# A change to a kernel

A Trainium2 kernel in raw Bass. Each change is traced through the code before it is run; then its result is given, and at the end why.

## The inputs

The reference program's inputs, by name, type and shape:

~~~text
x: float32 [6250, 64]
src: int32 [200000]
dst: int32 [200000]
edge_attr_64: float32 [200000, 64]
edge_weight: float32 [200000]
L0_gnn_weights: float32 [5]
L0_gnn_Wgcn: float32 [64, 64]
L0_gnn_bgcn: float32 [64]
L0_gnn_Wsage_s: float32 [64, 64]
L0_gnn_Wsage_n: float32 [64, 64]
L0_gnn_bsage: float32 [64]
L0_gnn_gin_eps: float32 []
L0_gnn_Wgin: float32 [64, 64]
L0_gnn_bgin: float32 [64]
L0_gnn_Wgc1: float32 [64, 64]
L0_gnn_Wgc2: float32 [64, 64]
L0_gnn_bgc: float32 [64]
L0_gnn_Wedge: float32 [64, 64]
L0_gnn_bedge: float32 [64]
~~~

## The kernel

This version passes the check below. Parts that the changes do not touch are left out, as marked.

~~~python
from contextlib import ExitStack
import concourse.bass as bass
import numpy as np
from concourse import mybir
F32 = mybir.dt.float32
BF16 = mybir.dt.bfloat16
I32 = mybir.dt.int32
U32 = mybir.dt.uint32
ALU = mybir.AluOpType
ACT = mybir.ActivationFunctionType
AX = mybir.AxisListType
P = 128
N, D = 6250, 64
E = 200000
TILES = 8
CHUNK = P * TILES
CHUNKS = -(-E // CHUNK)
LAST_START = E - CHUNK
LAST_OLD = (CHUNKS - 1) * CHUNK - LAST_START
UNROLL = 4
STEPS = CHUNKS // UNROLL
EARLY = 20
LATE = CHUNKS - EARLY
LATE_STEPS = LATE // UNROLL
WINDOW = 48
WINDOWS = -(-N // WINDOW)
NT = -(-N // P)
NPAD = P * NT
# ... lines 29 to 40 stand in the diff
    with ctx:
        def sb(name, shape, dt=F32):
            return ctx.enter_context(nc.sbuf_tensor(name, shape, dt))
        def pb(name, shape):
            return ctx.enter_context(nc.psum_tensor(name, shape, F32))
        def sem(name):
            return ctx.enter_context(nc.semaphore(name))
        table = nc.dram_tensor("node_table", [NPAD, TROW], F32, kind="Internal").ap()
        LOW, HIGH = P, CHUNKS - P
        groups = ((0, P), (1, HIGH))
        sums = sb("sums", [P, 2, SUMS])
# ... lines 52 to 55 left out
        row_w = area[:, 4 * CHUNK:6 * CHUNK].rearrange("p (g e) -> p g e", g=2)
        attr = sb("attr", [P, UNROLL, TILES, D])
        FEATS, HOTS = UNROLL * TILES * BLOCK, UNROLL * TILES * 3 * WINDOW
        ring = sb("ring", [P, FEATS + HOTS])
        feat = ring[:, 0:FEATS].rearrange("p (u j b) -> p u j b", u=UNROLL, b=BLOCK)
# ... lines 61 to 66 stand in the diff
        unfit = sb("unfit", [P, 2])
        unfit_any = sb("unfit_any", [P, 1])
        fits = sb("fits", [P, 1])
        base = sb("base", [P, 2])
        base_row = sb("base_row", [1, CHUNKS], I32)
        passes = sb("passes", [1, 1], I32)
        e_src = sb("e_src", [P, CHUNKS + UNROLL, TILES], U32)
        e_dst = sb("e_dst", [P, CHUNKS, TILES])
        e_win = sb("e_win", [P, CHUNKS, TILES], BF16)
# ... lines 76 to 101 stand in the diff
        inv_count = sb("inv_count", [P, NT])
        table_sb = sb("table_sb", [P, NT, TROW])
        idx = sb("idx", [P, UNROLL, TILES], U32)
        wroot = sb("wroot", [P, UNROLL, TILES])
# ... lines 106 to 109 left out
        sizes = (2 * TILES * D, TILES * D, TILES * 3 * WINDOW, CHUNK, TILES * NT)
        ends = np.cumsum(sizes).tolist()
        early = sb("early", [P, ends[-1]])
        feat_e, attr_e, hot_e, high_e, low_e = (early[:, b - n:b] for b, n in zip(ends, sizes))
# ... lines 114 to 120 stand in the diff
        eps_sb = sb("eps_sb", [P, 1])
        eps_ln = sb("eps_ln", [P, 1])
        gin_scale = sb("gin_scale", [P, 1])
        W_node = sb("W_node", [D + 1, D])
        W_sum = sb("W_sum", [P, D])
        W_pair = sb("W_pair", [P, 2, D])
        h_node = parts_h[:, :].rearrange("p (t d) -> p t d", d=D)
        h = ring[:, 0:NT * D].rearrange("p (t d) -> p t d", d=D)
        h_tmp = ring[:, NT * D:(NT + 4 * GROUP) * D].rearrange("p (k t d) -> p k t d", k=4, d=D)
        squares = attr_flat[:, 0:2 * GROUP * D].rearrange("p (s t d) -> p s t d", s=2, d=D)
        mean = sb("mean", [P, NT])
# ... lines 132 to 146 stand in the diff
        dve_chain, pass_step = sem("dve_chain"), sem("pass_step")
        pool_chain = sem("pool_chain")
        unfit_ready, unfit_counted = sem("unfit_ready"), sem("unfit_counted")
# ... lines 150 to 162 stand in the diff
        attr_loaded = [sem(f"attr_loaded{u}") for u in range(UNROLL)]
        hot_made, wroot_ready, hots_ready = sem("hot_made"), sem("wroot_ready"), sem("hots_ready")
        summed_in = sem("summed_in")
        relu_ready = sem("relu_ready")
        chunk_product = sem("chunk_product")
        early_idx_loaded, early_gathered = sem("early_idx_loaded"), sem("early_gathered")
        src_all_loaded, attr_e_loaded = sem("src_all_loaded"), sem("attr_e_loaded")
        distance_ready, high_ready = sem("distance_ready"), sem("high_ready")
        roots_product, early_chain, early_copied = sem("roots_product"), sem("early_chain"), sem("early_copied")
        early_summed, early_hots_ready = sem("early_summed"), sem("early_hots_ready")
        early_relu_ready, early_product, early_added = sem("early_relu_ready"), sem("early_product"), sem("early_added")
        added = sem("added")
        weights_mixed = sem("weights_mixed")
        out_product, out_taken = sem("out_product"), sem("out_taken")
        centred, squared, var_ready, root_ready = sem("centred"), sem("squared"), sem("var_ready"), sem("root_ready")
        out_ready, stored = sem("out_ready"), sem("stored")
# ... lines 179 to 187 stand in the diff
            return flip_ps[(q - 1) % 2].rearrange("p (j c) -> p j c", j=4)[:, :, 0:n]
        def first_windows(eng, c, n):
            return nc.values_load_multi_w_load_instructions(
                base_row[0:1, bass.ds(c, n)], engines=(eng.engine,), min_val=0, max_val=N - 1,
                skip_runtime_bounds_check_because="destinations are nodes")[1]
        def window_at(first, v):
            return nc.s_assert_within(first + v * WINDOW, 0, NPAD,
                                      skip_runtime_bounds_check_because="first is 0 in all passes but the first")
# ... lines 196 to 205 left out
        ROWS_LOADED = 4 * 16
        def node_rows(t, rows):
# ... lines 208 to 210 left out
            rest = N - full * NT
            return ((v[0:cut], rows[0:cut]), (v[cut:full], rows[cut:full]),
                    (t[full * NT:N, :].rearrange("(p t) d -> p t d", p=1), rows[full:full + 1, 0:rest]))
        X_LOADED = 3 * 16
        @block.sync
        def _(sp):
            sp.dma_start(early_idx.bitcast(I32), src[0:EARLY * CHUNK].rearrange(
                "(c p j) -> p c j", p=P, j=TILES)).then_inc(early_idx_loaded, 16)
            load_rows(sp, dst, raw_dst, dst_loaded)
            load_rows(sp, src, raw_src, src_loaded)
# ... lines 221 to 232 stand in the diff
            sp.wait_ge(base_stored, 1)
            n_pass = sp.value_load(passes[0:1, 0:1], min_val=1, max_val=WINDOWS)
            with sp.Fori(0, n_pass) as v:
                def load_attributes(i, u):
                    start = (i * UNROLL + u + EARLY) * CHUNK
                    if u == UNROLL - 1:
                        start = nc.s_assert_within(
                            start - (i // (LATE_STEPS - 1)) * ((CHUNKS - 1) * CHUNK - LAST_START), min_val=0,
                            max_val=LAST_START, skip_runtime_bounds_check_because="the last chunk is moved back")
                    sp.wait_ge(relu_ready, v * LATE + i * UNROLL + u + 1)
                    sp.dma_start(attr[:, u, :, :].rearrange("p j d -> p (j d)"),
                                 edge_attr[bass.ds(start, CHUNK), :].rearrange(
                                     "(p j) d -> p (j d)", p=P)).then_inc(attr_loaded[u], 16)
                with sp.Fori(0, EARLY) as i:
# ... lines 247 to 253 stand in the diff
                            sp.wait_ge(early_relu_ready, v * EARLY + i + 1)
                            sp.dma_start(attr_e.rearrange("p j d -> p (j d)"),
                                         edge_attr[bass.ds(i * CHUNK, CHUNK), :].rearrange(
                                             "(p j) d -> p (j d)", p=P)).then_inc(attr_e_loaded, 16)
# ... lines 258 to 260 left out
            full, rest = N // NT, N % NT
# ... lines 262 to 275 left out
        def _(pool):
            nc.gpsimd.memset(ident[:], 0.0).then_inc(pool_chain, 1)
            nc.gpsimd.memset(row_far[:], 0.0).then_inc(pool_chain, 1)
            nc.gpsimd.memset(ones[:], 1.0).then_inc(consts, 1)
            pool.wait_ge(pool_chain, 2)
            nc.gpsimd.affine_select(out=ident[:], in_=ident[:], compare_op=ALU.not_equal, fill=1.0, base=0,
                                    pattern=[[-1, P]], channel_multiplier=1).then_inc(consts, 1)
            nc.gpsimd.affine_select(out=row_far[:, 0:LAST_OLD], in_=row_far[:, 0:LAST_OLD], compare_op=ALU.not_equal,
                                    fill=FAR, base=-(HIGH - 1), pattern=[[0, LAST_OLD]],
# ... lines 285 to 292 stand in the diff
                    nc.gpsimd.indirect_dma_start(
                        out=early_x[:, c, j], out_offset=None, in_=x,
                        in_offset=bass.IndirectOffsetOnAxis(ap=early_idx[:, c, j:j + 1], axis=0),
                    ).then_inc(early_gathered, 16)
                if c == 0:
                    nc.gpsimd.iota(root_part[:, NT:NT + 1], [[0, 1]], base=0, channel_multiplier=1,
                                   allow_small_or_imprecise_dtypes=True).then_inc(consts, 1)
                    nc.gpsimd.iota(minus_mid[:], [[0, 1]], base=-(NT // 2), channel_multiplier=-NT,
                                   allow_small_or_imprecise_dtypes=True).then_inc(consts, 1)
                    nc.gpsimd.memset(table_sb[:, :, D:TROW], 0.0).then_inc(pad_x, 1)
# ... lines 303 to 306 left out
            n_pass = pool.value_load(passes[0:1, 0:1], min_val=1, max_val=WINDOWS)
# ... lines 308 to 320 left out
        def _(act):
            load_rows(act, edge_weight, row_w, w_loaded)
            for k, W in enumerate((Wgcn, Wsage_s, Wsage_n, Wgin, Wgc1, Wgc2, Wedge)):
                for half in range(2):
                    act.dma_start(W_in[half * D:(half + 1) * D, k, :], W).then_inc(small_loaded, 16)
            for k, b in enumerate((bgcn, bsage, bgin, bgc, bedge)):
# ... lines 327 to 332 stand in the diff
                    act.wait_ge(src_loaded, ROWS_LOADED)
                    for g, n in groups:
                        nc.scalar.copy(row_src[0:n, g], raw_src[0:n, g]).then_inc(rows_ready, 1)
                for g, n in groups:
                    for half in range(TILES // 4):
# ... lines 338 to 391 stand in the diff
                            act.wait_ge(early_summed, v * EARLY + i + 1)
                            nc.scalar.activation(feat_e[:, :, 0:D], attr_e, ACT.Relu).then_inc(early_relu_ready, 1)
                with act.Fori(0, EARLY) as i:
                    act.wait_ge(src_all_loaded, (v * EARLY + i + 1) * 16)
                    nc.scalar.activation(high_e, src_all, ACT.Square, bias=minus_mid[:]).then_inc(distance_ready, 1)
                    act.wait_ge(early_product, v * EARLY + i + 1)
                    nc.scalar.copy(feat_e[:, :, D:2 * D], early_x[:, i]).then_inc(early_copied, 1)
# ... lines 399 to 404 stand in the diff
                    nc.scalar.activation(squares[:, g % 2], h[:, g * GROUP:(g + 1) * GROUP], ACT.Square).then_inc(squared, 1)
                if g > 0:
                    tiles = slice((g - 1) * GROUP, g * GROUP)
                    act.wait_ge(var_ready, g)
                    nc.scalar.activation(deg_root[:, tiles], var[:, tiles], ACT.Sqrt, bias=eps_ln[:], scale=1.0 / D
                                         ).then_inc(root_ready, 1)
        @block.vector
        def _(dve):
            chain = [0]
            def link(ins):
# ... lines 415 to 427 stand in the diff
            for g, n in groups:
                nc.vector.tensor_reduce(out=least[0:n, g:g + 1], in_=raw_dst[0:n, g], axis=AX.X, op=ALU.min)
                last = nc.vector.tensor_reduce(out=most[0:n, g:g + 1], in_=raw_dst[0:n, g], axis=AX.X, op=ALU.max)
            link(last)
            link(nc.vector.tensor_tensor(out=unfit[:], in0=most[:], in1=least[:], op=ALU.subtract))
            link(nc.vector.tensor_scalar(unfit[:], unfit[:], WINDOW - 0.5, None, ALU.is_gt))
            nc.vector.tensor_reduce(out=unfit_any[:], in_=unfit[:], axis=AX.X, op=ALU.max).then_inc(unfit_ready, 1)
# ... lines 435 to 440 left out
            nc.vector.scalar_tensor_tensor(out=row_dst[0:HIGH, 1], in0=raw_dst[0:HIGH, 1], scalar=base[0:HIGH, 1:2],
                                           in1=row_far[0:HIGH], op0=ALU.subtract, op1=ALU.add).then_inc(base_ready, 1)
            dve.wait_ge(base_flipped, 1)
            nc.vector.tensor_copy(base_row[:], misc_ps[0:1, P:P + CHUNKS]).then_inc(base_stored, 1)
            q = 0
            for g, n in groups:
                for half in range(TILES // 4):
                    q += 1
# ... lines 449 to 502 stand in the diff
            lo, hi = slice(0, D), slice(D, P)
            def scaled(to, of, by):
                return nc.vector.tensor_scalar(to, of, by, None, ALU.mult)
            def plus(to, of, by):
# ... lines 507 to 516 left out
            link(plus(W_node[D:D + 1], b_in[D:D + 1, 1], mix_sb[D:D + 1, 1:2]))
            plus(W_node[lo], W_in[lo, GC1], mix_sb[lo, 3:4])
            link(plus(W_node[D:D + 1], b_in[D:D + 1, 2], mix_sb[D:D + 1, 2:3]))
            nc.vector.tensor_tensor(out=W_node[lo], in0=W_node[lo], in1=ident[lo, 0:D], op=ALU.add)
# ... lines 521 to 536 stand in the diff
            nc.vector.tensor_copy(table_sb[:, :, D:D + 1], inv_root[:, :].unsqueeze(2)).then_inc(table_ready, 1)
            dve.wait_ge(sums_zeroed, 2)
# ... lines 539 to 545 stand in the diff
                        c = i * UNROLL + u + EARLY
                        it = v * LATE + i * UNROLL + u
                        turn = v * LATE_STEPS + i + 1
# ... lines 549 to 552 left out
                        dve.wait_ge(gathered[u], turn * (16 * TILES))
                        nc.vector.tensor_tensor(out=wroot[:, u], in0=e_w[:, c], in1=feat[:, u, :, 2 * D],
                                                op=ALU.mult).then_inc(wroot_ready, 1)
# ... lines 556 to 560 left out
                    def add(u):
# ... lines 562 to 577 left out
                    if early:
                        first, = first_windows(dve, i, 1)
# ... lines 580 to 582 left out
                def add_sums(acc, first, done):
                    to = bass.ds(window_at(first, v), WINDOW)
# ... lines 585 to 599 left out
                    def then(ins):
                        steps[0] += 1
                        ins.then_inc(early_chain, 1)
                        dve.wait_ge(early_chain, count + steps[0])
# ... lines 604 to 627 left out
            def combine(g):
                tiles, s = slice(g * GROUP, (g + 1) * GROUP), g % 2
# ... lines 630 to 642 left out
            def scale(g):
                tiles = slice(g * GROUP, (g + 1) * GROUP)
# ... lines 645 to 647 left out
            for g in range(GROUPS + 1):
                if g < GROUPS:
                    combine(g)
                if g > 0:
                    tiles = slice((g - 1) * GROUP, g * GROUP)
                    dve.wait_ge(squared, g)
                    nc.vector.tensor_reduce(out=var[:, tiles], in_=squares[:, (g - 1) % 2], axis=AX.X, op=ALU.add).then_inc(var_ready, 1)
                if g > 1:
                    scale(g - 2)
            scale(GROUPS - 1)
        @block.tensor
        def _(pe):
# ... lines 660 to 666 stand in the diff
            for g, n in groups:
                last = nc.tensor.transpose(misc_ps[0:1, P + g * P:P + g * P + n], base[0:n, g:g + 1], ident[0:n, 0:n])
            last.then_inc(base_flipped, 1)
            q = 0
            for k, rows in enumerate((row_dst, row_w, row_src)):
                if k == 1:
                    pe.wait_ge(w_loaded, ROWS_LOADED)
                for g, n in groups:
# ... lines 675 to 677 left out
                    for half in range(TILES // 4):
# ... lines 679 to 681 left out
                        elif q > DST_FLIPS + 2:
                            pe.wait_ge(flip_used, q - 2 - DST_FLIPS)
                        for j in range(4):
                            last = nc.tensor.transpose(flip_ps[(q - 1) % 2][:, j * P:j * P + n],
                                                       v[0:n, 4 * half + j], ident[0:n, 0:n])
# ... lines 687 to 729 stand in the diff
                        last = nc.tensor.matmul(to[:, 0:3 * WINDOW], features[:, j, 0:2 * D],
                                                hots[:, j].rearrange("p k n -> p (k n)"),
# ... lines 732 to 737 stand in the diff
                            last = nc.tensor.matmul(root_ps[:, j * (NT + 1):(j + 1) * (NT + 1)],
                                                    high_e[:, j:CHUNK:TILES], root_part[:, :], start=True, stop=True)
                        last.then_inc(roots_product, 1)
                    for u in range(UNROLL):
# ... lines 742 to 745 left out
                        segment_sums(acc_ps[u % 2], feat[:, u], hot[:, u]).then_inc(chunk_product, 1)
                        if early and u == 1:
                            pe.wait_ge(early_relu_ready, v * EARLY + i + 2)
                            pe.wait_ge(early_hots_ready, v * EARLY + i + 1)
                            pe.wait_ge(early_added, (v * EARLY + i + 1) * 3)
                            segment_sums(acc_e, feat_e, hot_e).then_inc(early_product, 1)
                with pe.Fori(0, EARLY) as i:
                    late_step(i, True)
                with pe.Fori(EARLY, LATE_STEPS) as i:
# ... lines 755 to 761 stand in the diff
                for k, to, W in ((0, sum_ps[g % 2], W_sum[:, :]), (1, pair_ps[g % 2], W_pair[:, :, :].rearrange("p a d -> p (a d)"))):
                    for n in range(GROUP):
                        t = g * GROUP + n
                        last = nc.tensor.matmul(to[:, n], sums[:, k, t:t + (P - 1) * NT + 1:NT], W, start=True, stop=True)
                last.then_inc(out_product, 1)
# ... lines 767 to 783 left out
~~~

## The check

Each version is built for the chip and then run in the instruction-level simulator with its race detector on. The run must end, and the outputs must be finite and agree with the reference within bounds. A version can fail by a data race, a semaphore race, a deadlock, NaN or inf, wrong values, a read of memory that it has not written, or a refusal by the build. The simulator fills memory that was never written with NaN and refuses most reads of bytes that still belong to an earlier tile.

## Change 1, to the kernel above

~~~diff
--- before.py
+++ after.py
@@ -29,12 +29,13 @@
 SUMS = NPAD + WINDOW
 TROW = D + 4
 BLOCK = D + TROW
-DEG_CHUNKS = 2
-DEG_SLOTS = 4
+BITS = WINDOW.bit_length()
+SHIFTED = NT + NT
+PAD = 1 << (BITS - 1)
 FAR = 1.0e6
 EPS = 1e-5
 GROUP = 7
-assert CHUNKS == STEPS * UNROLL and EARLY % UNROLL == 0 and EARLY <= LATE_STEPS and NT >= WINDOW and NT % GROUP == 0 and UNROLL == 2 * DEG_CHUNKS
+assert CHUNKS == STEPS * UNROLL and EARLY % UNROLL == 0 and EARLY <= LATE_STEPS and NT >= WINDOW and NT % GROUP == 0 and 2 * PAD > WINDOW
 def build(nc, x, src, dst, edge_attr, edge_weight, mix, Wgcn, bgcn, Wsage_s, Wsage_n, bsage,
           gin_eps, Wgin, bgin, Wgc1, Wgc2, bgc, Wedge, bedge, out):
     ctx = ExitStack()
@@ -61,6 +62,8 @@
         hot = ring[:, FEATS:FEATS + HOTS].rearrange("p (u j k n) -> p u j k n", u=UNROLL, k=3, n=WINDOW)
         attr_flat = attr[:, :, :, :].rearrange("p u j b -> p (u j b)")
         row_far = ring[:, SUMS + 12 * D:SUMS + 12 * D + CHUNK]
+        kept = ring[:, 0:CHUNK]
+        signs = ring[:, CHUNK:2 * CHUNK]
         row_dst = attr_flat[:, 0:2 * CHUNK].rearrange("p (g e) -> p g e", g=2)
         least = sb("least", [P, 2])
         most = sb("most", [P, 2])
@@ -76,26 +79,32 @@
         scratch = sb("scratch", [P, CHUNKS * TILES])
         e_tmp = scratch[:, :].rearrange("p (c j) -> p c j", j=TILES)
         e_w = sb("e_w", [P, CHUNKS, TILES])
-        assert NT * D * 2 == CHUNKS * TILES * 4
         parts_h = sb("parts_h", [P, NT * D])
-        w_parts = parts_h[:, :].bitcast(BF16).rearrange("p (c j k) -> p c j k", j=TILES, k=4)
         ident = sb("ident", [P, P])
         ones = sb("ones", [P, P])
         iota_b = sb("iota_b", [P, NT], BF16)
         minus_mid = sb("minus_mid", [P, 1])
         at = SUMS + 12 * D + CHUNK
-        iota_t = ring[:, at:at + WINDOW * DEG_CHUNKS * TILES // 2].bitcast(BF16).rearrange("p (n j) -> p n j", n=WINDOW)
-        at += WINDOW * DEG_CHUNKS * TILES // 2
         assert FEATS <= SUMS and at + EARLY * TILES <= FEATS + HOTS
         early_idx = ring[:, at:at + EARLY * TILES].bitcast(U32).rearrange("p (c j) -> p c j", j=TILES)
         win_off = sb("win_off", [P, 1])
         zero = sb("zero", [P, 1])
-        w_stage = sb("w_stage", [P, DEG_SLOTS, DEG_CHUNKS, TILES, 4], BF16)
-        hot_b = scratch[:, :].bitcast(BF16)[:, 0:DEG_SLOTS * WINDOW * DEG_CHUNKS * TILES].rearrange(
-            "p (s n j) -> p s n j", s=DEG_SLOTS, n=WINDOW)
-        deg_sum = ring[:, 0:SUMS]
-        deg_node = scratch[:, 0:2 * 4 * NT].rearrange("p (k t) -> p k t", t=NT)
-        deg_max = sb("deg_max", [P, NT, 2])
+        at = 2 * CHUNK
+        def piece(n):
+            nonlocal at
+            at += n
+            return ring[:, at - n:at]
+        slots, cuts, row_starts = piece(WINDOW), piece(WINDOW + 1), piece(P + 2)
+        at_least = piece(2 * (P + 2)).rearrange("p (g n) -> p g n", g=2)
+        row_hot = piece(2 * (P + 2)).rearrange("p (g n) -> p g n", g=2)
+        signed = piece(2 * (WINDOW + 1)).rearrange("p (g n) -> p g n", g=2)
+        at_node, row_no, rest, bit, bit_off = piece(2), piece(2), piece(2), piece(2 * BITS), piece(2 * BITS)
+        bit, bit_off = (t.rearrange("p (k g) -> p k g", g=2) for t in (bit, bit_off))
+        window_deg = piece(2 * 2 * 2 * (PAD + SHIFTED)).rearrange("p (s g k n) -> p s g k n", s=2, g=2, k=2)
+        unmoved = piece(2 * 2 * SHIFTED).rearrange("p (g k n) -> p g k n", g=2, k=2)
+        assert at <= SUMS
+        deg_node = scratch[:, 0:2 * NT].rearrange("p (k t) -> p k t", t=NT)
+        deg_max = sb("deg_max", [P, 2, NT])
         deg_root = sb("deg_root", [P, NT])
         root_part = sb("root_part", [P, NT + 1])
         inv_root = root_part[:, 0:NT]
@@ -114,7 +123,8 @@
         feat_e, attr_e, low_e = (t.rearrange("p (j n) -> p j n", j=TILES) for t in (feat_e, attr_e, low_e))
         hot_e = hot_e.rearrange("p (j k n) -> p j k n", j=TILES, k=3)
         src_all = high_e.bitcast(I32)
-        xT = early[0:D + 1, 0:2 * GROUP * P].rearrange("p (s c) -> p s c", s=2)
+        xT = sb("xT", [D + 1, P])
+        x_tile = sb("x_tile", [P, D])
         W_in = ring[:, SUMS:SUMS + 7 * D].rearrange("p (k d) -> p k d", d=D)
         b_in = ring[0:D + 1, SUMS + 7 * D:SUMS + 12 * D].rearrange("p (k d) -> p k d", d=D)
         mix_sb = sb("mix_sb", [P, 5])
@@ -132,15 +142,16 @@
         var = sb("var", [P, NT])
         psum = pb("psum", [P, 8 * 512])
         bank = [psum[:, k * 512:(k + 1) * 512] for k in range(8)]
-        acc_ps, flip_ps, misc_ps, node_ps, deg_ps = bank[0:2], bank[2:4], bank[4], bank[5:7], bank[0:2] + bank[5:7]
+        acc_ps, flip_ps, misc_ps, x_ps, node_ps = bank[0:2], bank[2:4], bank[4], bank[2][0:D, 0:P], bank[3][:, 0:D]
         acc_e, root_ps = bank[7], bank[4]
-        x_ps = [psum[0:D, s * 1024:s * 1024 + GROUP * P] for s in range(2)]
+        w_ps = psum[:, 0:1024], psum[:, 5 * 512:7 * 512]
+        deg_ps = bank[7][:, 0:2 * NT].rearrange("p (k t) -> p k t", t=NT)
         sum_ps = [psum[:, s * 2048:s * 2048 + GROUP * D].rearrange("p (t c) -> p t c", c=D) for s in range(2)]
         pair_ps = [psum[:, s * 2048 + 512:s * 2048 + 512 + GROUP * 2 * D].rearrange("p (t c) -> p t c", c=2 * D)
                    for s in range(2)]
         dst_loaded, src_loaded, w_loaded = sem("dst_loaded"), sem("src_loaded"), sem("w_loaded")
         far_ready, pad_x, pair_zeroed, sums_zeroed = sem("far_ready"), sem("pad_x"), sem("pair_zeroed"), sem("sums_zeroed")
-        ones_part, deg_zeroed, zero_ready = sem("ones_part"), sem("deg_zeroed"), sem("zero_ready")
+        zero_ready = sem("zero_ready")
         x_loaded, small_loaded = sem("x_loaded"), sem("small_loaded")
         consts = sem("consts")
         gathers_begun, windows_set = sem("gathers_begun"), sem("windows_set")
@@ -150,13 +161,13 @@
         base_ready, base_flipped, base_stored = sem("base_ready"), sem("base_flipped"), sem("base_stored")
         rows_ready, flipped, flip_used = sem("rows_ready"), sem("flipped"), sem("flip_used")
         dst_flip_used = sem("dst_flip_used")
-        w_high, w_split = sem("w_high"), sem("w_split")
-        w_staged, src_wrapped = sem("w_staged"), sem("src_wrapped")
-        deg_summed, deg_turned = sem("deg_summed"), sem("deg_turned")
-        hot_b_ready, deg_product, deg_added = sem("hot_b_ready"), sem("deg_product"), sem("deg_added")
+        src_wrapped, w_lifted = sem("src_wrapped"), sem("w_lifted")
+        cuts_set, signs_summed = sem("cuts_set"), sem("signs_summed")
+        deg_chain, windows_moved = sem("deg_chain"), sem("windows_moved")
+        deg_product, deg_added = sem("deg_product"), sem("deg_added")
         root_in, root_out = sem("root_in"), sem("root_out")
         table_ready, table_stored = sem("table_ready"), sem("table_stored")
-        x_flipped, x_flip_used, ones_row = sem("x_flipped"), sem("x_flip_used"), sem("ones_row")
+        tile_taken, x_flipped, x_flip_used, ones_row = sem("tile_taken"), sem("x_flipped"), sem("x_flip_used"), sem("ones_row")
         node_product, node_taken = sem("node_product"), sem("node_taken")
         staged = sem("staged")
         gathered = [sem(f"gathered{u}") for u in range(UNROLL)]
@@ -179,9 +190,10 @@
         FLIPS = 3 * 2 * (TILES // 4)
         DST_FLIPS = FLIPS // 3
         GROUPS = NT // GROUP
+        ALONE = NT - LATE_STEPS
+        def node_tile(i):
+            return ALONE + i
         block = ctx.enter_context(nc.Block())
-        flat_w, flat_tmp = e_w[:, :, :].rearrange("p c j -> p (c j)"), scratch[:, :]
-        parts = w_parts[:, :, :, :].rearrange("p c j k -> p (c j) k")
         def flip_place(t, g, n, half):
             return t[:, g * P:g * P + n, 4 * half:4 * half + 4].rearrange("p c j -> p j c")
         def flip_of(q, n):
@@ -221,12 +233,6 @@
             sp.wait_ge(pad_x, 2)
             for of, to in node_rows(x, table_sb[:, :, 0:D]):
                 sp.dma_start(to, of).then_inc(x_loaded, 16)
-            sp.wait_ge(deg_summed, 1)
-            for k in range(DEG_CHUNKS):
-                for part in range(4):
-                    row = 32 * k + part
-                    sp.dma_start(deg_node[:, 4 * k + part, :],
-                                 deg_sum[row:row + 1, 0:NPAD].rearrange("k (p t) -> k p t", t=NT)).then_inc(deg_turned, 16)
             sp.wait_ge(table_ready, 1)
             sp.dma_start(table.rearrange("(p t) d -> p (t d)", p=P),
                          table_sb[:, :, :].rearrange("p t d -> p (t d)")).then_inc(table_stored, 16)
@@ -247,7 +253,6 @@
                     for u in range(UNROLL):
                         load_attributes(i, u)
                         if u == 1:
-                            sp.wait_ge(node_taken, GROUPS)
                             sp.wait_ge(roots_product, v * EARLY + i + 1)
                             sp.dma_start(src_all, src[bass.ds(i * CHUNK, CHUNK)].rearrange("(a e) -> a e", a=1)
                                          .to_broadcast([P, CHUNK])).then_inc(src_all_loaded, 16)
@@ -285,8 +290,9 @@
                                     channel_multiplier=1).then_inc(far_ready, 1)
             nc.gpsimd.iota(iota_b[:], [[1, NT]], base=0, channel_multiplier=0,
                            allow_small_or_imprecise_dtypes=True).then_inc(consts, 1)
-            nc.gpsimd.iota(iota_t[:], [[1, WINDOW], [0, DEG_CHUNKS * TILES]], base=0, channel_multiplier=0,
-                           allow_small_or_imprecise_dtypes=True).then_inc(consts, 1)
+            for t, step, n in ((slots, 1, WINDOW), (cuts, 1, WINDOW + 1), (row_starts, NT, P + 2)):
+                nc.gpsimd.iota(t, [[step, n]], base=0, channel_multiplier=0,
+                               allow_small_or_imprecise_dtypes=True).then_inc(consts, 1)
             pool.wait_ge(early_idx_loaded, 16)
             for c in range(EARLY):
                 for j in range(TILES):
@@ -327,6 +333,9 @@
                 act.dma_start(b_in[D:D + 1, k, :], b.rearrange("(a d) -> a d", a=1)).then_inc(small_loaded, 16)
             act.dma_start(mix_sb[:, :], mix.rearrange("(a k) -> a k", a=1).to_broadcast([P, 5])).then_inc(small_loaded, 16)
             act.dma_start(eps_sb[:, :], gin_eps.to_broadcast([P, 1])).then_inc(small_loaded, 16)
+            act.wait_ge(w_loaded, ROWS_LOADED)
+            for g, n in groups:
+                nc.scalar.copy(w_ps[g][0:n], row_w[0:n, g]).then_inc(w_lifted, 1)
             q = DST_FLIPS
             for to in (e_w, e_src):
                 if to is e_src:
@@ -338,54 +347,51 @@
                         q += 1
                         act.wait_ge(flipped, q)
                         nc.scalar.copy(flip_place(to, g, n, half), flip_of(q, n)).then_inc(flip_used, 1)
-                if to is e_w:
-                    act.wait_ge(flip_used, q - DST_FLIPS)
-                    nc.scalar.copy(parts[:, :, 0], flat_w).then_inc(w_high, 1)
             act.wait_ge(flip_used, FLIPS - DST_FLIPS)
             nc.scalar.copy(idx[:, :, :], e_src[:, EARLY:EARLY + UNROLL]).then_inc(staged, UNROLL)
             nc.scalar.copy(e_src[:, CHUNKS:CHUNKS + UNROLL], e_src[:, EARLY:EARLY + UNROLL]).then_inc(src_wrapped, 1)
             act.wait_ge(src_wrapped, 1)
+            for t in range(ALONE):
+                act.wait_ge(x_flipped, t + 1)
+                if t == 0:
+                    act.wait_ge(ones_row, 1)
+                nc.scalar.copy(xT[0:D], x_ps).then_inc(x_flip_used, 1)
+                act.wait_ge(node_product, t + 1)
+                nc.scalar.copy(h_node[:, t], node_ps).then_inc(node_taken, 1)
             act.wait_ge(base_stored, 1)
             n_pass = act.value_load(passes[0:1, 0:1], min_val=1, max_val=WINDOWS)
-            act.wait_ge(w_split, 1)
-            act.wait_ge(ones_part, 1)
             with act.Fori(0, n_pass) as v:
-                act.wait_ge(deg_product, v * 2 * STEPS + DEG_SLOTS)
-                def stage_weights(i, half):
-                    for s in range(2):
-                        act.wait_ge(deg_product, v * 2 * STEPS + i * 2 + s + 1)
-                        nc.scalar.copy(w_stage[:, 2 * half + s],
-                                       w_parts[:, bass.ds(i * UNROLL + s * DEG_CHUNKS, DEG_CHUNKS)]).then_inc(w_staged, 1)
-                with act.Fori(0, STEPS // 2) as i2:
-                    stage_weights(i2 * 2, 0)
-                    stage_weights(i2 * 2 + 1, 1)
-                stage_weights(STEPS - 1, 0)
+                act.wait_ge(cuts_set, v + 1)
+                for n in range(WINDOW + 1):
+                    for g, rows in groups:
+                        last = nc.scalar.activation(signs[0:rows], row_dst[0:rows, g], ACT.Sign, bias=cuts[0:rows, n:n + 1],
+                                                    scale=-1.0, accum_out=signed[0:rows, g, n:n + 1])
+                last.then_inc(signs_summed, 1)
             act.wait_ge(zero_ready, 1)
-            for k in range(2):
-                nc.scalar.copy(sums[:, k], zero[:, 0:1].to_broadcast([P, SUMS])).then_inc(sums_zeroed, 1)
+            nc.scalar.copy(sums[:, 0], zero[:, 0:1].to_broadcast([P, SUMS])).then_inc(sums_zeroed, 1)
             act.wait_ge(root_in, 1)
-            nc.scalar.activation(deg_root[:], deg_max[:, :, 0], ACT.Sqrt).then_inc(root_out, 1)
-            for g in range(GROUPS + 1):
-                if g < GROUPS:
-                    act.wait_ge(x_flipped, g + 1)
-                    if g == 0:
-                        act.wait_ge(ones_row, 1)
-                    nc.scalar.copy(xT[0:D, g % 2], x_ps[g % 2]).then_inc(x_flip_used, 1)
-                if g > 0:
-                    act.wait_ge(node_product, g)
-                    nc.scalar.copy(h_node[:, (g - 1) * GROUP:g * GROUP],
-                                   node_ps[(g - 1) % 2][:, 0:GROUP * D].rearrange("p (t d) -> p t d", d=D)
-                                   ).then_inc(node_taken, 1)
+            nc.scalar.activation(deg_root[:], deg_max[:, 0], ACT.Sqrt).then_inc(root_out, 1)
             act.sem_inc(relu_ready, UNROLL)
             act.sem_inc(early_relu_ready, 1)
-            act.wait_ge(consts, 6)
-            act.wait_ge(node_taken, GROUPS)
+            act.wait_ge(consts, 8)
             act.wait_ge(early_gathered, EARLY * TILES * 16)
             with act.Fori(0, n_pass) as v:
                 def late_step(i, early):
                     for u in range(UNROLL):
                         act.wait_ge(gathered[u], (v * LATE_STEPS + i + 1) * (16 * TILES))
                         nc.scalar.copy(idx[:, u], e_src[:, (i + 1) * UNROLL + u + EARLY]).then_inc(staged, 1)
+                        if u == 0:
+                            step = v * LATE_STEPS + i + ALONE
+                            act.wait_ge(node_product, step)
+                            was = nc.s_assert_within(node_tile(i - 1) + (LATE_STEPS - 1 - i) // (LATE_STEPS - 1) * LATE_STEPS, ALONE,
+                                                     NT - 1, skip_runtime_bounds_check_because="the tile before, or the last one")
+                            nc.scalar.copy(h_node[:, bass.ds(was, 1)].rearrange("p t d -> p (t d)"), node_ps).then_inc(node_taken, 1)
+                            act.wait_ge(x_flipped, step + 1)
+                            nc.scalar.copy(xT[0:D], x_ps).then_inc(x_flip_used, 1)
+                            after = nc.s_assert_within(node_tile(i + 1) - i // (LATE_STEPS - 1) * LATE_STEPS, ALONE, NT - 1,
+                                                       skip_runtime_bounds_check_because="the next tile, or the first one")
+                            nc.scalar.copy(x_tile[:], table_sb[:, bass.ds(after, 1), 0:D].rearrange("p t d -> p (t d)")
+                                           ).then_inc(tile_taken, 1)
                         act.wait_ge(summed_in, v * LATE + i * UNROLL + u + 1)
                         nc.scalar.activation(feat[:, u, :, 0:D], attr[:, u], ACT.Relu).then_inc(relu_ready, 1)
                         if early and u == 1:
@@ -399,6 +405,8 @@
                     late_step(i, True)
                 with act.Fori(EARLY, LATE_STEPS) as i:
                     late_step(i, False)
+            act.wait_ge(node_product, n_pass * LATE_STEPS + ALONE)
+            nc.scalar.copy(h_node[:, NT - 1], node_ps).then_inc(node_taken, 1)
             for g in range(GROUPS + 1):
                 if g < GROUPS:
                     act.wait_ge(centred, g + 1)
@@ -415,13 +423,14 @@
                 chain[0] += 1
                 ins.then_inc(dve_chain, 1)
                 dve.wait_ge(dve_chain, chain[0])
-            dve.sem_inc(deg_added, DEG_SLOTS * DEG_CHUNKS)
             dve.sem_inc(added, 2 * 3)
             dve.sem_inc(early_added, 3)
             nc.vector.memset(zero[:], 0.0).then_inc(zero_ready, 1)
-            nc.vector.memset(w_parts[:, :, :, 3:4], 1.0).then_inc(ones_part, 1)
-            nc.vector.memset(deg_sum[:], 0.0).then_inc(deg_zeroed, 1)
+            nc.vector.memset(sums[:, 1], 0.0).then_inc(sums_zeroed, 1)
             nc.vector.memset(eps_ln[:], EPS)
+            nc.vector.memset(xT[D:D + 1], 1.0).then_inc(ones_row, 1)
+            nc.vector.memset(deg_node, 0.0)
+            nc.vector.memset(row_hot, 0.0)
             nc.vector.memset(least[:], 0.0)
             link(nc.vector.memset(most[:], 0.0))
             dve.wait_ge(dst_loaded, ROWS_LOADED)
@@ -449,54 +458,6 @@
                     dve.wait_ge(flipped, q)
                     nc.vector.tensor_copy(flip_place(e_dst, g, n, half), flip_of(q, n)).then_inc(dst_flip_used, 1)
             dve.wait_ge(dst_flip_used, DST_FLIPS)
-            dve.wait_ge(w_high, 1)
-            link(nc.vector.tensor_tensor(out=flat_tmp, in0=flat_w, in1=parts[:, :, 0], op=ALU.subtract))
-            link(nc.vector.tensor_copy(parts[:, :, 1], flat_tmp))
-            nc.vector.tensor_tensor(out=parts[:, :, 2], in0=flat_tmp, in1=parts[:, :, 1], op=ALU.subtract).then_inc(w_split, 1)
-            dve.wait_ge(w_split, 1)
-            n_pass = dve.value_load(passes[0:1, 0:1], min_val=1, max_val=WINDOWS)
-            def window(v, count):
-                nc.vector.tensor_scalar(e_tmp[:], e_dst[:], win_off[:, 0:1], -1.0, ALU.subtract, ALU.max).then_inc(pass_step, 1)
-                dve.wait_ge(pass_step, count + v * 3 + 1)
-                nc.vector.tensor_scalar(e_win[:], e_tmp[:], float(WINDOW), None, ALU.min).then_inc(pass_step, 1)
-                nc.vector.tensor_scalar(win_off[:], win_off[:], float(WINDOW), None, ALU.add).then_inc(pass_step, 1)
-                dve.wait_ge(pass_step, count + v * 3 + 3)
-                dve.sem_inc(windows_set, 1)
-            dve.wait_ge(consts, 4)
-            link(nc.vector.memset(win_off[:], 0.0))
-            dve.wait_ge(deg_zeroed, 1)
-            with dve.Fori(0, n_pass) as v:
-                window(v, 0)
-                def one_hots(i, half):
-                    before = dve.snap(v * 2 * STEPS + i * 2)
-                    for s in range(2):
-                        slot = 2 * half + s
-                        dve.wait_ge(deg_product, before + (s + 1))
-                        tiles = e_win[:, bass.ds(i * UNROLL + s * DEG_CHUNKS, DEG_CHUNKS)].rearrange("p c j -> p (c j)")
-                        nc.vector.tensor_tensor(
-                            out=hot_b[:, slot], in0=tiles.unsqueeze(1).to_broadcast([P, WINDOW, DEG_CHUNKS * TILES]),
-                            in1=iota_t[:, :, :], op=ALU.is_equal).then_inc(hot_b_ready, 1)
-                def add_degrees(i, half):
-                    firsts = first_windows(dve, i * UNROLL, UNROLL)
-                    for s in range(2):
-                        slot = 2 * half + s
-                        dve.wait_ge(deg_product, v * 2 * STEPS + i * 2 + (s + 1 + DEG_SLOTS))
-                        dve.wait_ge(deg_added, v * CHUNKS + i * UNROLL + (s + DEG_SLOTS) * DEG_CHUNKS)
-                        for k in range(DEG_CHUNKS):
-                            u = s * DEG_CHUNKS + k
-                            to = deg_sum[32 * k:32 * k + 4, bass.ds(window_at(firsts[u], v), WINDOW)]
-                            nc.vector.tensor_tensor(out=to, in0=to, in1=deg_ps[slot][32 * k:32 * k + 4, 0:WINDOW],
-                                                    op=ALU.add).then_inc(deg_added, 1)
-                one_hots(0, 0)
-                with dve.Fori(0, STEPS // 2) as i2:
-                    one_hots(i2 * 2 + 1, 1)
-                    add_degrees(i2 * 2, 0)
-                    one_hots(i2 * 2 + 2, 0)
-                    add_degrees(i2 * 2 + 1, 1)
-                add_degrees(STEPS - 1, 0)
-            dve.wait_ge(deg_added, n_pass * CHUNKS + DEG_SLOTS * DEG_CHUNKS)
-            dve.sem_inc(deg_summed, 1)
-            nc.vector.memset(xT[D:D + 1], 1.0).then_inc(ones_row, 1)
             dve.wait_ge(small_loaded, 16 * 21)
             dve.wait_ge(pair_zeroed, 1)
             GCN, SAGE_S, SAGE_N, GIN, GC1, GC2, EDGE = range(7)
@@ -521,16 +482,71 @@
             link(plus(W_node[D:D + 1], b_in[D:D + 1, 3], mix_sb[D:D + 1, 3:4]))
             link(plus(W_node[D:D + 1], b_in[D:D + 1, 4], mix_sb[D:D + 1, 4:5]))
             dve.sem_inc(weights_mixed, 1)
-            dve.wait_ge(deg_turned, 16 * 8)
-            high, mid, low, count = (deg_node[:, k::4, :] for k in range(4))
-            for to, of in ((high, mid), (high, low)):
-                link(nc.vector.tensor_tensor(out=to, in0=to, in1=of, op=ALU.add))
-            for k, of in enumerate((deg_node[:, 0::4], deg_node[:, 3::4])):
-                last = nc.vector.tensor_tensor(out=deg_max[:, :, k], in0=of[:, 0], in1=of[:, 1], op=ALU.add)
-            link(last)
-            nc.vector.tensor_scalar(deg_max[:], deg_max[:], 1.0, None, ALU.max).then_inc(root_in, 1)
+            n_pass = dve.value_load(passes[0:1, 0:1], min_val=1, max_val=WINDOWS)
+            def window(v, count):
+                nc.vector.tensor_scalar(e_tmp[:], e_dst[:], win_off[:, 0:1], -1.0, ALU.subtract, ALU.max).then_inc(pass_step, 1)
+                dve.wait_ge(pass_step, count + v * 3 + 1)
+                nc.vector.tensor_scalar(e_win[:], e_tmp[:], float(WINDOW), None, ALU.min).then_inc(pass_step, 1)
+                nc.vector.tensor_scalar(win_off[:], win_off[:], float(WINDOW), None, ALU.add).then_inc(pass_step, 1)
+                dve.wait_ge(pass_step, count + v * 3 + 3)
+                dve.sem_inc(windows_set, 1)
+            dve.wait_ge(consts, 6)
+            nc.vector.tensor_copy(at_node, base[:])
+            link(nc.vector.tensor_scalar(cuts, cuts, -0.5, None, ALU.add))
+            dve.wait_ge(w_lifted, 2)
+            DEG_LINKS = 6 + 4 * BITS
+            with dve.Fori(0, n_pass) as v:
+                before = dve.snap(v * DEG_LINKS)
+                links = [0]
+                def then(ins):
+                    links[0] += 1
+                    ins.then_inc(deg_chain, 1)
+                    dve.wait_ge(deg_chain, before + links[0])
+                dve.sem_inc(cuts_set, 1)
+                nc.vector.memset(window_deg, 0.0)
+                for g in range(2):
+                    last = nc.vector.tensor_scalar(at_least[:, g], row_starts, at_node[:, g:g + 1], None, ALU.is_le)
+                then(last)
+                nc.vector.tensor_tensor(out=row_hot[:, :, 1:], in0=at_least[:, :, 0:P + 1], in1=at_least[:, :, 1:], op=ALU.subtract)
+                then(nc.vector.tensor_reduce(out=row_no, in_=at_least, axis=AX.X, op=ALU.add))
+                then(nc.vector.tensor_scalar(row_no, row_no, -float(NT), float(NT), ALU.mult, ALU.add))
+                then(nc.vector.tensor_tensor(out=rest, in0=row_no, in1=at_node, op=ALU.add))
+                for k in reversed(range(BITS)):
+                    then(nc.vector.tensor_scalar(bit[:, k], rest, float(1 << k), None, ALU.is_ge))
+                    then(nc.vector.scalar_tensor_tensor(out=rest, in0=bit[:, k], scalar=-float(1 << k), in1=rest,
+                                                        op0=ALU.mult, op1=ALU.add))
+                then(nc.vector.tensor_scalar(bit_off, bit, -1.0, 1.0, ALU.mult, ALU.add))
+                for n in range(WINDOW):
+                    for g, rows in groups:
+                        last = nc.vector.scalar_tensor_tensor(
+                            out=kept[0:rows], in0=row_dst[0:rows, g], scalar=slots[0:rows, n:n + 1], in1=w_ps[g][0:rows],
+                            op0=ALU.is_equal, op1=ALU.mult, accum_out=window_deg[0:rows, 0, g, 0, PAD + n:PAD + n + 1])
+                dve.wait_ge(signs_summed, v + 1)
+                for g, rows in groups:
+                    last = nc.vector.tensor_tensor(out=window_deg[0:rows, 0, g, 1, PAD:PAD + WINDOW], in0=signed[0:rows, g, 1:],
+                                                   in1=signed[0:rows, g, 0:WINDOW], op=ALU.subtract)
+                then(last)
+                for turn, k in enumerate(reversed(range(BITS))):
+                    of, to = window_deg[:, turn % 2], window_deg[:, 1 - turn % 2]
+                    for g, rows in groups:
+                        last = nc.vector.tensor_scalar(unmoved[0:rows, g], of[0:rows, g, :, PAD:], bit_off[0:rows, k, g:g + 1], None, ALU.mult)
+                    then(last)
+                    for g, rows in groups:
+                        last = nc.vector.scalar_tensor_tensor(
+                            out=to[0:rows, g, :, PAD:], in0=of[0:rows, g, :, PAD - (1 << k):PAD - (1 << k) + SHIFTED],
+                            scalar=bit[0:rows, k, g:g + 1], in1=unmoved[0:rows, g], op0=ALU.mult, op1=ALU.add)
+                    if k:
+                        then(last)
+                last.then_inc(windows_moved, 1)
+                dve.wait_ge(deg_product, v + 1)
+                for t in (at_node, slots, cuts):
+                    nc.vector.tensor_scalar(t, t, float(WINDOW), None, ALU.add)
+                then(nc.vector.tensor_tensor(out=deg_node, in0=deg_node, in1=deg_ps, op=ALU.add))
+                assert links[0] == DEG_LINKS and BITS % 2 == 0
+            nc.vector.tensor_scalar(deg_max[:, 0], deg_node[:, 0], 1.0, None, ALU.max)
+            nc.vector.tensor_scalar(deg_max[:, 1], deg_node[:, 1], 0.5, 1.0, ALU.mult, ALU.max).then_inc(root_in, 1)
             dve.wait_ge(root_in, 1)
-            link(nc.vector.reciprocal(inv_count[:], deg_max[:, :, 1]))
+            link(nc.vector.reciprocal(inv_count[:], deg_max[:, 1]))
             dve.wait_ge(root_out, 1)
             link(nc.vector.reciprocal(inv_root[:], deg_root[:]))
             dve.wait_ge(x_loaded, X_LOADED)
@@ -539,7 +555,7 @@
             dve.wait_ge(early_gathered, EARLY * TILES * 16)
             link(nc.vector.memset(win_off[:], 0.0))
             with dve.Fori(0, n_pass) as v:
-                window(v, n_pass * 3)
+                window(v, 0)
                 def late_step(i, early):
                     firsts = first_windows(dve, EARLY + i * UNROLL, UNROLL)
                     def features(u):
@@ -660,7 +676,7 @@
             pe.sem_inc(chunk_product, UNROLL)
             pe.sem_inc(roots_product, 1)
             pe.sem_inc(early_product, 1)
-            pe.wait_ge(consts, 4)
+            pe.wait_ge(consts, 6)
             pe.wait_ge(unfit_ready, 1)
             nc.tensor.matmul(misc_ps[:, 0:1], ones[:], unfit_any[:], start=True, stop=True).then_inc(unfit_counted, 1)
             pe.wait_ge(base_ready, 1)
@@ -687,43 +703,27 @@
                         last.then_inc(flipped, 1)
             pe.wait_ge(base_stored, 1)
             n_pass = pe.value_load(passes[0:1, 0:1], min_val=1, max_val=WINDOWS)
-            pe.sem_inc(deg_product, DEG_SLOTS)
+            pe.wait_ge(x_loaded, X_LOADED)
+            pe.wait_ge(weights_mixed, 1)
+            pe.wait_ge(flip_used, FLIPS - DST_FLIPS)
+            def flip_x(tile):
+                nc.tensor.transpose(x_ps, tile, ident[:]).then_inc(x_flipped, 1)
+            def node_part():
+                nc.tensor.matmul(node_ps, xT[:, :], W_node[:, :], start=True, stop=True).then_inc(node_product, 1)
+            for t in range(ALONE):
+                flip_x(table_sb[:, t, 0:D])
+                pe.wait_ge(x_flip_used, t + 1)
+                node_part()
+                pe.wait_ge(node_taken, t + 1)
+            flip_x(table_sb[:, ALONE, 0:D])
             with pe.Fori(0, n_pass) as v:
-                def sum_degrees(i, half):
-                    for s in range(2):
-                        slot, step = 2 * half + s, v * 2 * STEPS + i * 2 + s
-                        pe.wait_ge(hot_b_ready, step + 1)
-                        pe.wait_ge(w_staged, step + 1)
-                        pe.wait_ge(deg_added, (step + 1) * DEG_CHUNKS)
-                        for k in range(DEG_CHUNKS):
-                            for j in range(TILES):
-                                last = nc.tensor.matmul(deg_ps[slot][32 * k:32 * k + 4, 0:WINDOW], w_stage[:, slot, k, j],
-                                                        hot_b[:, slot, :, k * TILES + j], start=(j == 0), stop=(j == TILES - 1))
-                        last.then_inc(deg_product, 1)
-                with pe.Fori(0, STEPS // 2) as i2:
-                    sum_degrees(i2 * 2, 0)
-                    sum_degrees(i2 * 2 + 1, 1)
-                sum_degrees(STEPS - 1, 0)
-            pe.wait_ge(deg_summed, 1)
-            pe.wait_ge(x_loaded, X_LOADED)
-            pe.wait_ge(flip_used, FLIPS - DST_FLIPS)
-            for g in range(GROUPS + 1):
-                if g < GROUPS:
-                    if g >= 2:
-                        pe.wait_ge(x_flip_used, g - 1)
-                    for n in range(GROUP):
-                        last = nc.tensor.transpose(x_ps[g % 2][:, n * P:(n + 1) * P], table_sb[:, g * GROUP + n, 0:D], ident[:])
-                    last.then_inc(x_flipped, 1)
-                if g == 1:
-                    pe.wait_ge(weights_mixed, 1)
-                if g > 0:
-                    pe.wait_ge(x_flip_used, g)
-                    if g > 2:
-                        pe.wait_ge(node_taken, g - 2)
-                    for n in range(GROUP):
-                        last = nc.tensor.matmul(node_ps[(g - 1) % 2][:, n * D:(n + 1) * D],
-                                                xT[:, (g - 1) % 2, n * P:(n + 1) * P], W_node[:, :], start=True, stop=True)
-                    last.then_inc(node_product, 1)
+                pe.wait_ge(windows_moved, v + 1)
+                for g, rows in groups:
+                    for part in range(2):
+                        last = nc.tensor.matmul(deg_ps, row_hot[0:rows, g, 1 - part:1 - part + P],
+                                                window_deg[0:rows, 0, g, :, PAD + part * NT:PAD + (part + 1) * NT],
+                                                start=(g, part) == (0, 0), stop=(g, part) == (1, 1))
+                last.then_inc(deg_product, 1)
             with pe.Fori(0, n_pass) as v:
                 def segment_sums(to, features, hots):
                     for j in range(TILES):
@@ -732,6 +732,12 @@
                                                 start=(j == 0), stop=(j == TILES - 1))
                     return last
                 def late_step(i, early):
+                    step = v * LATE_STEPS + i + ALONE
+                    pe.wait_ge(x_flip_used, step + 1)
+                    pe.wait_ge(node_taken, step + 1)
+                    node_part()
+                    pe.wait_ge(tile_taken, v * LATE_STEPS + i + 1)
+                    flip_x(x_tile[:])
                     if early:
                         pe.wait_ge(high_ready, v * EARLY + i + 1)
                         for j in range(TILES):
@@ -755,7 +761,7 @@
                     late_step(i, False)
             pe.wait_ge(early_added, (n_pass * EARLY + 1) * 3)
             pe.wait_ge(added, (n_pass * LATE + 2) * 3)
-            pe.wait_ge(node_taken, GROUPS)
+            pe.wait_ge(node_taken, n_pass * LATE_STEPS + ALONE + 1)
             for g in range(GROUPS):
                 if g >= 2:
                     pe.wait_ge(out_taken, g - 1)
~~~

### Trace

1. Hunks in order.
- Constants: BITS = 6, SHIFTED = 98, PAD = 32 replace the DEG constants.
- Ring views: kept, signs, slots, cuts, row_starts, at_least, row_hot, signed, bits, window_deg, unmoved. deg_node is now 98 columns of scratch; w_stage, hot_b, iota_t and w_parts go.
- xT leaves `early` for its own buffer; x_tile is new.
- PSUM: x_ps in bank 2, node_ps in bank 3, w_ps in banks 0-1 and 5-6, deg_ps in bank 7.
- Semaphores are replaced; ALONE = 49 - 44 = 5.
- SP: the deg_turned loads and a node_taken wait go.
- Pool: three iotas instead of one.
- ACT: w lift, ALONE loop, Sign sums, one node tile per late step.
- DVE: weights move ahead of a new degree loop; sums[:, 1] is zeroed early; `window(v, 0)`.
- PE: ALONE loop, degree matmuls, `node_part`/`flip_x` in late_step.

2. Ring space. From 2048: slots 2096, cuts 2145, row_starts 2275, at_least 2535, row_hot 2795, signed 2893, three pairs 2899, bits 2923, window_deg (8*130) 3963, unmoved (4*98) 4355. This is under SUMS = 6320, so W_in and row_far above it are clear. feat and hot reuse these bytes: gathers read the table stored after `table_ready`, and DVE writes hots later, behind its `then` and `root_in` waits. SBUF grows by 512 + 256 - 512 = 256 bytes; the total cannot be formed because lines 52-55 and 106-109 are left out.

3. consts. Pool now counts ones, ident, iota_b and three iotas = 6, then root_part and minus_mid = 8. DVE and PE wait 6, ACT waits 8. The counts agree.

4. Do the removed w_high and w_split leave e_w unordered? ACT waits `flip_used, FLIPS - DST_FLIPS` (8), much later increments `root_out`, and DVE waits root_out before wroot reads e_w. That chain orders it.

5. w lift. ACT waits w_loaded and writes row_w to banks 0,1 and 5,6 as fp32, which the PSUM rules allow. Flips use 2,3 and misc uses 4. DVE waits `w_lifted, 2`. acc_ps in banks 0,1 is written only after hots that DVE makes after the degree loop. Each scalar_tensor_tensor has a single PSUM tensor input.

6. sums. DVE zeroes sums[:, 1] at the start; ACT zeroes sums[:, 0] after the Sign loop; `sums_zeroed, 2` needs both. The definition of `area` is unseen, so whether it shares sums[:, 1] cannot be told.

7. Degree arithmetic. at_least holds r+1 ones with r = floor(at/49); row_hot[1+r] = 1 and row_hot[0] = 0 from memset. row_no becomes -49r, so rest is 0..48, within six bits. Example at_node = 100: r = 2, rest = 2, only bit 1 set. The largest occupied shifted index is 48 + 47 = 95 < 98. The pad [0:32] stays zero in both slots after the memset and is never written. Six turns end in slot 0, which PE reads. Part 0 takes row_hot[1:129], landing on row r; part 1 takes row_hot[0:128], landing on r+1 with columns 49..97. Correct for node p*49+t.

8. Links: 4 + 12 + 1 + 1 + (6 + 5) + 1 = 30; DEG_LINKS = 6 + 24 = 30. The assert holds, and `before` is 0, 30, 60.

9. Counts by Sign. ACT gives sign(n - 0.5 - row_dst) summed; adjacent differences are twice the count, and DVE scales by 0.5. FAR entries cancel. cuts_set rises after `link` or `then`, so cuts are complete; DVE changes cuts only after signs_summed and deg_product. Does ACT read row_dst after attr is loaded over it? SP waits relu_ready, incremented after ACT's `wait_ge(root_in, 1)`, which follows signs_summed. Closed.

10. kept and signs are rewritten 96 and 98 times without waits. They are write-after-write on one FIFO engine and nobody reads them; the accumulators go to distinct columns. window_deg reads come after `then(last)`. ScalarE and VectorE queues are strict FIFO, which supports the order of these writes.

11. deg_ps. The first matmul has start, four matmuls cover the same columns and partitions, the last has stop. DVE waits `deg_product, v + 1`; the next pass's PE waits windows_moved. acc_e shares bank 7, but its first write waits early_hots_ready, made later on DVE. deg_node lies in scratch under e_tmp; `window` runs after root_in is awaited, so deg_max has been made.

12. ALONE loop. t = 0: PE flips into bank 2 (x_flipped 1), ACT fills xT (x_flip_used 1) after ones_row, PE multiplies into bank 3 (node_product 1), ACT copies (node_taken 1). t = 4 ends at 5; PE then flips tile 5 (x_flipped 6). weights_mixed needs small_loaded and pair_zeroed; no printed wait there depends on ACT's loop.

13. Late step v = 0, i = 0: step = 5. ACT waits node_product 5, writes h_node[48] (a stale tile, rewritten at the end), node_taken 6; x_flipped 6, xT = tile 5, x_flip_used 6; x_tile = tile 6, tile_taken 1. PE waits 6 and 6, multiplies (node_product 6), waits tile_taken 1, flips (x_flipped 7). i = 20: was = 24, after = 26. i = 43: was = 47, after = 49 + 43 - 43 - 44 = 5, the first tile of a next pass. After the loop ACT waits node_product 44n+5 and copies tile 48; node_taken 44n+6 is what PE waits. Exact.

14. Can late_step deadlock? PE at step i waits ACT's u = 0 block, which comes after gathered[0] and before summed_in. That gather needs only the previous step's work. ACT's node_product and x_flipped come from PE's step i-1. roots_product now waits behind this, but src_all for step i uses the previous count. No cycle in the printed lines.

15. Overwrites: xT is written after node_product covers its last reader; x_tile after x_flipped covers its last flip; x_ps is refilled after x_flip_used; node_ps after node_taken. The removed SP wait on node_taken guarded xT inside `early`, and xT no longer lies there. h_node no longer shares with w_parts. Final pair_ps touches banks 1,2 and 5,6 and sum_ps banks 0 and 4, after node_taken.

16. windows_set is now incremented n_pass times instead of 2*n_pass. Its waiter, if any, is in lines left out, so it cannot be decided. Merging `table_sb[:, bass.ds(after, 1), 0:D]` into (t d) has t of size 1, so one run of 64 results; the Trainium skill does not say how the builder treats it. base on group 1 partitions 68..127 is also written in unseen lines; those rows are not used by the matmuls.

17. No printed fault was found. The riskiest new access is the shared xT/x_ps/node_ps rotation across ACT and PE, closed by `pe.wait_ge(x_flip_used, step + 1)`, `pe.wait_ge(node_taken, step + 1)` and ACT's node_product and x_flipped waits. What remains is an unseen windows_set wait, if there is one, which could hang. The forecast is that the version passes.

Verdict before the run: it passes the check (chance of passing: 69 in 100).

### Result

The version failed with a data race.

~~~text
RaceCondition: Single-core race (core 0)
WRITE(ring) without proper synchronization with prior op WRITE(ring) which is DVE instruction #63, but this WRITE is only synchronized with DVE instructions through #62.
Prior Instruction I-1555 : DVE TensorScalarPtr wait:S[deg_chain]>=R[DVE_tmp_1552] out=[dt.float32@ring_set:[[8832, 128], [1, 1024]], dt.float32@ring_set+2955:[[8832, 128], [1, 1]]] in=[dt.float32@attr_set:[[2048, 128], [1, 1024]], dt.float32@ring_set+2048:[[8832, 128], [1, 1]], dt.float32@psum_set:[[4096, 128], [1, 1024]]] op0=AluOpType.is_equal reverse0=False op1=AluOpType.mult reverse1=False apply_transpose=False is_tensor_scalar_addr=False is_scalar_tensor_tensor=True is_tensor_tensor_scan=False negate_second_output=False 
Current Instruction I-1556 : DVE TensorScalarPtr out=[dt.float32@ring_set:[[8832, 68], [1, 1024]], dt.float32@ring_set+3215:[[8832, 68], [1, 1]]] in=[dt.float32@attr_set+1024:[[2048, 68], [1, 1024]], dt.float32@ring_set+2048:[[8832, 68], [1, 1]], dt.float32@psum_set+2560:[[4096, 68], [1, 1024]]] op0=AluOpType.is_equal reverse0=False op1=AluOpType.mult reverse1=False apply_transpose=False is_tensor_scalar_addr=False is_scalar_tensor_tensor=True is_tensor_tensor_scan=False negate_second_output=False 
~~~

## Trying a fix

The message says that I-1556 writes `ring` while synchronized only through DVE instruction #62, not with #63, the prior write I-1555. Both outputs start at `ring_set` column 0: they are `kept` for groups 0 and 1. The accumulators, 2955 = 2923 + 32 and 3215 = 2955 + 260, do not overlap. The added `kept` loop issues 96 such writes per pass without a wait, so step 10's appeal to queue order does not order them for the check. ACT's added `signs` loop repeats the slip 98 times. Each rewrite must wait for the previous write's completion. Separate outputs for every turn do not fit the ring, so `deg_chain` serves DVE, and `signs_summed`, counted per activation, serves ACT.

~~~diff
--- before.py
+++ after.py
@@ -363,9 +363,10 @@
             with act.Fori(0, n_pass) as v:
                 act.wait_ge(cuts_set, v + 1)
+                before = act.snap(v * (2 * (WINDOW + 1)))
                 for n in range(WINDOW + 1):
                     for g, rows in groups:
-                        last = nc.scalar.activation(signs[0:rows], row_dst[0:rows, g], ACT.Sign, bias=cuts[0:rows, n:n + 1],
-                                                    scale=-1.0, accum_out=signed[0:rows, g, n:n + 1])
-                last.then_inc(signs_summed, 1)
+                        nc.scalar.activation(signs[0:rows], row_dst[0:rows, g], ACT.Sign, bias=cuts[0:rows, n:n + 1],
+                                             scale=-1.0, accum_out=signed[0:rows, g, n:n + 1]).then_inc(signs_summed, 1)
+                        act.wait_ge(signs_summed, before + (2 * n + g + 1))
             act.wait_ge(zero_ready, 1)
             nc.scalar.copy(sums[:, 0], zero[:, 0:1].to_broadcast([P, SUMS])).then_inc(sums_zeroed, 1)
@@ -495,5 +496,5 @@
             link(nc.vector.tensor_scalar(cuts, cuts, -0.5, None, ALU.add))
             dve.wait_ge(w_lifted, 2)
-            DEG_LINKS = 6 + 4 * BITS
+            DEG_LINKS = 6 + 4 * BITS + 2 * WINDOW
             with dve.Fori(0, n_pass) as v:
                 before = dve.snap(v * DEG_LINKS)
@@ -519,8 +520,8 @@
                 for n in range(WINDOW):
                     for g, rows in groups:
-                        last = nc.vector.scalar_tensor_tensor(
+                        then(nc.vector.scalar_tensor_tensor(
                             out=kept[0:rows], in0=row_dst[0:rows, g], scalar=slots[0:rows, n:n + 1], in1=w_ps[g][0:rows],
-                            op0=ALU.is_equal, op1=ALU.mult, accum_out=window_deg[0:rows, 0, g, 0, PAD + n:PAD + n + 1])
-                dve.wait_ge(signs_summed, v + 1)
+                            op0=ALU.is_equal, op1=ALU.mult, accum_out=window_deg[0:rows, 0, g, 0, PAD + n:PAD + n + 1]))
+                dve.wait_ge(signs_summed, (v + 1) * (2 * (WINDOW + 1)))
                 for g, rows in groups:
                     last = nc.vector.tensor_tensor(out=window_deg[0:rows, 0, g, 1, PAD:PAD + WINDOW], in0=signed[0:rows, g, 1:],
~~~

Every write of `kept` and `signs` now completes before the next one starts. `DEG_LINKS` becomes 30 + 96 = 126, which the assert checks, and ACT raises `signs_summed` by 98 per pass, which DVE awaits as a whole. No memory is added. The new risk is the number of register-held wait values in the unrolled bodies. A fault hidden later, above all any unseen wait on `windows_set`, could still appear, so confidence is moderate. Chance of passing: 72 in 100.

The patched version passed the check.

The run confirms that the reported race is gone and that 126 links per pass satisfy the assert; the patched version was not run on a chip. The order is real, one wait per write to the shared buffer. The printed lines show no result that the waits on `kept` change. The `signs` edit was not tested alone, so its need is not proven. The worries about registers and `windows_set` did not come about.

## Why change 1 failed

The rule comes from the message: for the check, a second Vector write to the same bytes needs a wait or an explicit drain between the two, even though one engine issues both. Before the change, `one_hots` waited on `deg_product` before each write to `hot_b[:, slot]`. The new loop dropped that habit along with the slots.

On a chip only the checker objects: no printed line reads `kept`, and each sum goes to its own column. The Trainium skill's VectorE page says that a Vector DRAIN does not secure a read after a write.

The trace in hindsight. Step 10 went wrong. It stood on the right lines, "rewritten 96 and 98 times without waits", and closed them with "write-after-write on one FIFO engine and nobody reads them". That took queue order for completion order. That nobody reads `kept` is true and decides the chip's case, not the checker's.

The printed code gave the sign: the surrounding DVE code puts `link` or `then` between dependent instructions, while this loop sets `last` 96 times and hands none of them to `then`. Step 10 had already seen the overlap; what it left out was to ask which wait orders the second write after the first.

Step 9 took one increment on the last Sign to cover all 98 accumulators; no run shows that as a fault. The sums in steps 2, 3 and 8 recount correctly for the version traced. Step 17's "No printed fault was found" fell with step 10, and the access that it called riskiest was not the one reported.

To carry over. When a change uses an instruction only for its accumulator, list its discarded full-size output as a write too: repeated ScalarE or VectorE writes to one scratch buffer need a completion wait or an explicit drain between them for this race detector, even on one engine and even if nothing reads them.
